# A change to a kernel

A Trainium2 kernel in raw Bass. Each change is traced through the code before it is run; then its result is given, and at the end why.

## The inputs

From the reference program:

~~~python
kernel_name = 'mk_xattn_ffn_d1_seqx_r8_7290b5'
~~~

The reference program's inputs, by name, type and shape:

~~~text
x: float32 [64, 64, 128]
ctx_1024: float32 [64, 64, 128]
L0_xattn_ln_g: float32 [128]
L0_xattn_ln_b: float32 [128]
L0_xattn_cln_g: float32 [128]
L0_xattn_cln_b: float32 [128]
L0_xattn_Wq: float32 [128, 1024]
L0_xattn_Wkv: float32 [128, 128]
L0_xattn_Wo: float32 [1024, 128]
L0_xattn_Wff1: float32 [128, 1024]
L0_xattn_Wff2: float32 [512, 128]
L0_ffn_ln1_g: float32 [128]
L0_ffn_ln1_b: float32 [128]
L0_ffn_ln2_g: float32 [128]
L0_ffn_ln2_b: float32 [128]
L0_ffn_wq: float32 [128, 128]
L0_ffn_bq: float32 [128]
L0_ffn_wk: float32 [128, 128]
L0_ffn_bk: float32 [128]
L0_ffn_wv: float32 [128, 128]
L0_ffn_bv: float32 [128]
L0_ffn_wo: float32 [128, 128]
L0_ffn_bo: float32 [128]
L0_ffn_gate_w: float32 [128, 8]
L0_ffn_gate_b: float32 [8]
L0_ffn_w1: float32 [8, 128, 512]
L0_ffn_b1: float32 [8, 512]
L0_ffn_w2: float32 [8, 512, 128]
L0_ffn_b2: float32 [8, 128]
~~~

## The kernel

This version passes the check below. Parts that the changes do not touch are left out, as marked.

~~~python
from contextlib import ExitStack
import concourse.bass as bass
from concourse import mybir
from concourse.alu_op_type import AluOpType as ALU
F32 = mybir.dt.float32
I32 = mybir.dt.int32
ACT = mybir.ActivationFunctionType
AX_X = mybir.AxisListType.X
P = 128
SEQ = 64
PER_TILE = P // SEQ
TILES = 4
GT = TILES * P
GB = GT // SEQ
HEADS = 16
HP = HEADS // 2
D1 = 64
D2 = P // HEADS
FF = 512
FC = FF // P
EXPERTS = 8
BLOCK = 256
BA = BLOCK // P
WIDE = 128
EPS = 1e-5
SCALE1 = float(D1) ** -0.5
SCALE2 = float(D2) ** -0.5
LN_G, LN_B, CLN_G, CLN_B, LN1_G, LN1_B, LN2_G, LN2_B, BQ, BK = range(10)
EW1, EW2, EB1, EB2, EN = 0, FF, FF + FC * P, FF + FC * P + FC, FF + FC * P + FC + P
RN, RT, RI, ROW = 0, P, 2 * P, 2 * P + 1
SLOTS = 4
def psum_uses(attn1, attn2, prepare, route):
    uses = []
    if attn1:
        uses += ["K", "V"]
    if attn2:
        uses += ["Y"]
    if route:
        uses += ["R"]
    if attn1:
        uses += [f"Q{h}" for h in range(HP)]
    for p in range(TILES):
        if attn1 and p:
            uses += [f"o1a{p - 1}", f"o1b{p - 1}"]
        if attn2 and p == 0:
            uses += ["H", "k2", "q2", "v2a", "v2b"]
        if attn1:
            uses += [f"fh{p}", f"fg{p}"]
        if attn2 and p:
            uses += [f"o2{p - 1}"]
    if attn1:
        uses += [f"o1a{TILES - 1}", f"o1b{TILES - 1}"]
    if attn1:
        uses += ["W"]
    if attn2:
        uses += [f"o2{TILES - 1}", "O", "P"]
    if prepare:
        uses += ["X", "C"]
    if attn2:
        uses += ["G", "L"]
    placed, bank = [], 0
    for name in uses:
        placed.append((name, bank))
        if not (attn1 and name in (f"o2{TILES - 1}", "O")):
            bank = 1 - bank
    return placed
MIDDLE_VECTOR_STEPS = 41
class Step:
    def __init__(self, g, attn1, attn2, prepare, route, before):
        self.g, self.attn1, self.attn2, self.prepare, self.route = g, attn1, attn2, prepare, route
        self.uses = psum_uses(attn1, attn2, prepare, route)
        self.used = [before(0), before(1)]
    def bank(self, name):
        return dict(self.uses)[name]
    def full(self, name):
        bank = self.bank(name)
        return self.used[bank] + [n for n, b in self.uses if b == bank].index(name) + 1
    def item1(self, p):
        return TILES * self.g + p
    def item2(self, p):
        return TILES * (self.g - 1) + p
def wait(engine, semaphore, value):
    if isinstance(value, int) and value <= 0:
        return
    engine.wait_ge(semaphore, value)
def build(nc, x, ctx_in, wq1, wk1, wv1, wo1, wff1, wff2, wq2, wk2, wv2, wo2, vectors, bv, bo, gate_w,
          gate_b, experts, out):
    tokens = x.shape[0]
    groups = tokens // GT
    tiles = tokens // P
    blocks = tokens // BLOCK + EXPERTS - 1
    room = tokens + BLOCK
    idle_at = EXPERTS * room
    sorted_in = nc.dram_tensor("sorted_in", [idle_at + BLOCK, ROW], F32, kind="Internal").ap()
    es = ExitStack()
    with es:
        def sb(name, shape, dt=F32):
            return es.enter_context(nc.sbuf_tensor(name, shape, dt))
        def ps(name, shape):
            return es.enter_context(nc.psum_tensor(name, shape, F32))
        def sem(name):
            return es.enter_context(nc.semaphore(name))
        wq1_s = sb("wq1_s", [P, HEADS * D1])
        wk1_s = sb("wk1_s", [P, 2, D1])
        wv1_s = sb("wv1_s", [P, D1])
        wo1_s = sb("wo1_s", [P, HP, P])
        wff1_s = sb("wff1_s", [P, 2 * FF])
        wff2_s = sb("wff2_s", [P, FC, P])
        wq2_s = sb("wq2_s", [P, P])
        wk2_s = sb("wk2_s", [P, P])
        wv2_s = sb("wv2_s", [P, P])
        wo2_s = sb("wo2_s", [P, P])
        vec = sb("vec", [P, 10])
        bv_s = sb("bv_s", [P, P])
        bo_s = sb("bo_s", [P, P])
        gw_s = sb("gw_s", [P, WIDE])
        gb_s = sb("gb_s", [P, EXPERTS])
        ident = sb("ident", [P, P])
        head_mask = sb("head_mask", [P, HEADS])
        below = sb("below", [P, P])
        ones = sb("ones", [P, 256])
        first_wins = sb("first_wins", [P, EXPERTS])
        starts = sb("starts", [P, blocks])
        room_at = sb("room_at", [P, EXPERTS])
        filling = sb("filling", [P, BA, ROW])
        ints = sb("ints", [P, EXPERTS + blocks], I32)
        ints_at = sb("ints_at", [P, EXPERTS], I32)
        ints_id = sb("ints_id", [P, TILES + BA], I32)
        x_s = sb("x_s", [P, tiles, P])
        expert_all = sb("expert_all", [P, EXPERTS, EN])
        c_s = expert_all[:].rearrange("p e n -> p (e n)")[:, 0:tiles * P].rearrange("p (t d) -> p t d", t=tiles)
        apart = -(-tiles * P // EN)
        xh = sb("xh", [P, TILES, P])
        ch = sb("ch", [P, TILES, P])
        xnT = sb("xnT", [P, GT])
        cnT = sb("cnT", [P, GT])
        kblock = sb("kblock", [P, GB, 2, SEQ])
        vblock = sb("vblock", [P, GB, 2, D1])
        qT = sb("qT", [P, HP, GT])
        oT = sb("oT", [P, HP, GT])
        tanh_g = sb("tanh_g", [P, GT])
        ffT = sb("ffT", [P, FC, GT])
        prob1 = sb("prob1", [P, HEADS, SEQ])
        prob2 = sb("prob2", [P, HEADS, SEQ])
        pT1 = sb("pT1", [P, HP, P])
        pT2 = sb("pT2", [P, HP, P])
        yT = sb("yT", [P, GT])
        x1 = sb("x1", [P, TILES, P])
        z = sb("z", [P, TILES, P])
        hn = sb("hn", [P, TILES, P])
        hnT = sb("hnT", [P, GT])
        q2T = sb("q2T", [P, GT])
        k2T = sb("k2T", [P, GT])
        v2block = sb("v2block", [P, GB, HP + WIDE // (PER_TILE * 2 * D2) - 1, 2, D2])
        kspread = sb("kspread", [P, 2, PER_TILE, HEADS, SEQ])
        o2 = sb("o2", [P, TILES, P])
        o2T = q2T
        h2T = hnT
        max1 = sb("max1", [P, HEADS])
        max2 = sb("max2", [P, HEADS])
        sum1 = sb("sum1", [P, HEADS])
        sum2 = sb("sum2", [P, HEADS])
        inv1 = sb("inv1", [P, HEADS])
        inv2 = sb("inv2", [P, HEADS])
        rows_out = sb("rows_out", [P, TILES, ROW])
        logits = sb("logits", [P, TILES, EXPERTS])
        chosen_wide = sb("chosen_wide", [P, WIDE])
        chosen = chosen_wide[:, 0:TILES * EXPERTS].rearrange("p (t e) -> p t e", t=TILES)
        lmax = sb("lmax", [P, TILES])
        rank_count = sb("rank_count", [P, 2, TILES, EXPERTS])
        next_at = sb("next_at", [P, TILES + 1, EXPERTS])
        spots = sb("spots", [P, TILES, EXPERTS])
        position = sb("position", [P, TILES])
        position_i = sb("position_i", [P, TILES], I32)
        filling_at = sb("filling_at", [P, EXPERTS], I32)
        rows_of = sb("rows_of", [P, EXPERTS])
        padded = sb("padded", [P, EXPERTS])
        padded_end = sb("padded_end", [P, EXPERTS])
        compare = sb("compare", [P, EXPERTS, blocks])
        compare_b = sb("compare_b", [P, blocks, EXPERTS])
        jumps = sb("jumps", [P, blocks, EXPERTS])
        block_expert = sb("block_expert", [P, blocks])
        block_expert_i = sb("block_expert_i", [P, blocks], I32)
        block_at = sb("block_at", [P, blocks])
        block_at_i = sb("block_at_i", [P, blocks], I32)
        token_i = sb("token_i", [P, SLOTS, BA], I32)
        stat, mv, var, rstd, shift_n = ({which: sb(f"{name}_{which}", [P, n] + rest)
                                         for which, n in (("rows", TILES), ("next", 2 * TILES))}
                                        for name, rest in (("stat", [6]), ("mv", [2]), ("var", []), ("rstd", []),
                                                           ("shift", [])))
        minus_half = sb("minus_half", [P, 2 * TILES])
        carrier = sb("carrier", [P, 1])
        def from_buffer(buffer, at, shape):
            names = "abcd"[:len(buffer.shape) - 1]
            flat = buffer[:].rearrange(f"p {' '.join(names)} -> p ({' '.join(names)})")
            if len(shape) == 1:
                return flat[:, at:at + shape[0]]
            return flat[:, at:at + shape[0] * shape[1]].rearrange("p (a b) -> p a b", a=shape[0])
        expert_w = [from_buffer(oT, i * EN, [EN]) for i in range(SLOTS - 1)] + [from_buffer(kspread, 0, [EN])]
        block_rows = [from_buffer(qT, i * BA * ROW, [BA, ROW]) for i in range(SLOTS)]
        y_rows = [from_buffer(qT, SLOTS * BA * ROW + i * BLOCK, [BA, P]) for i in range(SLOTS)]
        blockT = [from_buffer(kspread, EN + i * BLOCK, [BLOCK]) for i in range(2)]
        mid = [from_buffer(ffT, i * FC * BLOCK, [FC, BLOCK]) for i in range(2)]
        score1 = ps("score1", [P, HEADS, SEQ])
        score2 = ps("score2", [P, HEADS, SEQ])
        transposed = ps("transposed", [P, HP, P])
        shared = [ps(f"shared{i}", [P, GT]) for i in range(2)]
        weights_in = sem("weights_in")
        rows0_in = sem("rows0_in")
        rows_in = sem("rows_in")
        filled = sem("filled")
        const_step = sem("const_step")
        const_ready = sem("const_ready")
        half_w = sem("half_w")
        var_ready = sem("var_ready")
        rstd_ready = sem("rstd_ready")
        next_var_ready = sem("next_var_ready")
        next_rstd_ready = sem("next_rstd_ready")
        next_shift_ready = sem("next_shift_ready")
        x_once = sem("x_once")
        next_rows = sem("next_rows")
        dve_done = sem("dve_done")
        bank_full = [sem(f"bank_full{i}") for i in range(2)]
        bank_free = [sem(f"bank_free{i}") for i in range(2)]
        score1_full = sem("score1_full")
        score1_free = sem("score1_free")
        exp1_done = sem("exp1_done")
        inv1_ready = sem("inv1_ready")
        prob1_ready = sem("prob1_ready")
        score2_full = sem("score2_full")
        score2_free = sem("score2_free")
        exp2_done = sem("exp2_done")
        inv2_ready = sem("inv2_ready")
        prob2_ready = sem("prob2_ready")
        tr_full = sem("tr_full")
        tr_free = sem("tr_free")
        tanh_done = sem("tanh_done")
        hn_ready = sem("hn_ready")
        spread_ready = sem("spread_ready")
        h2_ready = sem("h2_ready")
        chosen_ready = sem("chosen_ready")
        positions_ready = sem("positions_ready")
        filling_at_ready = sem("filling_at_ready")
        blocks_ready = sem("blocks_ready")
        scattered = sem("scattered")
        experts_in = sem("experts_in")
        block_in = [sem(f"block_in{i}") for i in range(SLOTS)]
        block_turned = sem("block_turned")
        block_T = sem("block_T")
        expert_w_ready = sem("expert_w_ready")
        mid_full = sem("mid_full")
        mid_ready = sem("mid_ready")
        y_full = sem("y_full")
        rest_ready = sem("rest_ready")
        y_ready = sem("y_ready")
        out_stored = [sem(f"out_stored{i}") for i in range(SLOTS)]
        FIRST = dict(attn1=True, attn2=False, prepare=True, route=False)
        SECOND = dict(attn1=True, attn2=True, prepare=True, route=False)
        MID = dict(attn1=True, attn2=True, prepare=True, route=True)
        LAST = dict(attn1=True, attn2=True, prepare=False, route=True)
        DRAIN = dict(attn1=False, attn2=True, prepare=False, route=True)
        ROUTE = dict(attn1=False, attn2=False, prepare=False, route=True)
        def in_bank(kind, b):
            return sum(bank == b for _, bank in psum_uses(**kind))
        def first_step():
            return Step(0, before=lambda b: 1, **FIRST)
        def second_step():
            return Step(1, before=lambda b: 1 + in_bank(FIRST, b), **SECOND)
        def at_middle(g, b):
            return 1 + in_bank(FIRST, b) + in_bank(SECOND, b) + (g - 2) * in_bank(MID, b)
        def middle_step(g):
            return Step(g, before=lambda b: at_middle(g, b), **MID)
        def last_step():
            return Step(groups - 1, before=lambda b: at_middle(groups - 1, b), **LAST)
        def drain_step():
            return Step(groups, before=lambda b: at_middle(groups - 1, b) + in_bank(LAST, b), **DRAIN)
        def route_step():
            return Step(groups + 1, before=lambda b: at_middle(groups - 1, b) + in_bank(LAST, b)
                        + in_bank(DRAIN, b), **ROUTE)
        def wait_read(engine, s, name):
            engine.wait_ge(bank_free[s.bank(name)], s.full(name))
        def group_rows(rows, g):
            return rows[:, bass.ds(g * TILES, TILES), :] if not isinstance(g, int) else \
                rows[:, g * TILES:(g + 1) * TILES, :]
        def run_pipeline(engine, body):
            body(first_step())
            body(second_step())
            with engine.Fori(2, groups - 1) as g:
                body(middle_step(g))
            body(last_step())
            body(drain_step())
            body(route_step())
        def transposes_before(s):
            if isinstance(s.g, int) and s.g == 0:
                return 0
            return TILES + (s.g - 1) * 2 * TILES
        tr_order = {}
        for kind, (a1, a2) in (("first", (True, False)), ("mid", (True, True)), ("drain", (False, True))):
            order = []
            for p in range(TILES):
                if a2 and p:
                    order.append(("2", p - 1))
                if a1:
                    order.append(("1", p))
            if a2:
                order.append(("2", TILES - 1))
            tr_order[(a1, a2)] = order
        def tr_index(s, which, p):
            return transposes_before(s) + tr_order[(s.attn1, s.attn2)].index((which, p))
        def mid_bank(slot, c):
            return (score1, score2)[slot][:].rearrange("p h j -> p (h j)")[:, c * BLOCK:(c + 1) * BLOCK]
        block = es.enter_context(nc.Block())
        WEIGHTS_IN = 16 * 16
        def for_blocks(engine, run):
            for s in range(SLOTS):
                run(s, s, 1)
            with engine.Fori(1, blocks // SLOTS) as i:
                for slot in range(SLOTS):
                    run(SLOTS * i + slot, slot, i + 1)
            for s in range(blocks // SLOTS * SLOTS, blocks):
                run(s, s % SLOTS, s // SLOTS + 1)
        def put_filling(engine, some):
            engine.wait_ge(filling_at_ready, 1)
            for e in some:
                at = engine.value_load(filling_at[0:1, e:e + 1], min_val=0, max_val=idle_at - BLOCK)
                engine.dma_start(sorted_in[bass.ds(at, BLOCK), :].rearrange("(p a) d -> p a d", p=P),
                                 filling[:]).then_inc(filled, 16)
        @block.sync
        def _(sp):
            xv = x.rearrange("(t p) d -> p t d", p=P)
            cv = ctx_in.rearrange("(t p) d -> p t d", p=P)
            sp.dma_start(x_s[:, 0:TILES, :], xv[:, 0:TILES, :]).then_inc(rows0_in, 16)
            sp.dma_start(c_s[:, 0:TILES, :], cv[:, 0:TILES, :]).then_inc(rows0_in, 16)
            sp.dma_start(vec[:], vectors).then_inc(weights_in, 16)
            for half in range(2):
                sp.dma_start(wk1_s[:, half, :], wk1).then_inc(weights_in, 16)
            sp.dma_start(wv1_s[:], wv1).then_inc(weights_in, 16)
            sp.dma_start(wq1_s[:], wq1).then_inc(weights_in, 16)
            sp.dma_start(wff1_s[:], wff1).then_inc(weights_in, 16)
            sp.dma_start(wff2_s[:], wff2.rearrange("(c p) n -> p c n", p=P)).then_inc(weights_in, 16)
            sp.dma_start(wo1_s[:], wo1.rearrange("(c p) n -> p c n", p=P)).then_inc(weights_in, 16)
            for to, of in ((wq2_s, wq2), (wk2_s, wk2), (wv2_s, wv2), (wo2_s, wo2)):
                sp.dma_start(to[:], of).then_inc(weights_in, 16)
            sp.wait_ge(const_ready, 1)
            sp.dma_start(gw_s[:, 0:EXPERTS], gate_w).then_inc(weights_in, 16)
            for to, of in ((bv_s, bv), (bo_s, bo), (gb_s, gate_b)):
                sp.dma_start(to[:], of.partition_broadcast(P)).then_inc(weights_in, 16)
            sp.dma_start(x_s[:, TILES:, :], xv[:, TILES:, :]).then_inc(rows_in, 16)
            sp.dma_start(c_s[:, TILES:, :], cv[:, TILES:, :]).then_inc(rows_in, 16)
            sp.dma_start(sorted_in[idle_at:idle_at + BLOCK, :].rearrange("(p a) d -> p a d", p=P), filling[:]).then_inc(
                filled, 16)
            sp.dma_start(expert_all[:, apart:, :], experts[apart:].rearrange("e p n -> p e n")).then_inc(experts_in, 16)
            sp.wait_ge(next_rows, 2 * groups)
            sp.dma_start(expert_all[:, 0:apart, :], experts[0:apart].rearrange("e p n -> p e n")).then_inc(
                experts_in, 16)
            def load_block(s, slot, nth):
                wait(sp, y_ready, s - SLOTS + 1)
                at = sp.value_load(block_at_i[0:1, bass.ds(s, 1)], min_val=0, max_val=idle_at)
                sp.dma_start(block_rows[slot], sorted_in[bass.ds(at, BLOCK), :].rearrange(
                    "(p a) d -> p a d", p=P)).then_inc(block_in[slot], 16)
            put_filling(sp, range(0, EXPERTS, 2))
            sp.wait_ge(blocks_ready, 1)
            sp.wait_ge(scattered, 16 * tiles)
            sp.wait_ge(filled, 16 * (1 + EXPERTS))
            for_blocks(sp, load_block)
            for slot in range(SLOTS):
                sp.wait_ge(out_stored[slot], 16 * BA * len(range(slot, blocks, SLOTS)))
        @block.gpsimd
        def _(pool):
            steps = [0]
            def step(ins):
                steps[0] += 1
                ins.then_inc(const_step, 1)
                pool.wait_ge(const_step, steps[0])
            nc.gpsimd.memset(ident[:], 0.0)
            nc.gpsimd.memset(head_mask[:], 1.0)
            nc.gpsimd.memset(kblock[:], 0.0)
            nc.gpsimd.memset(vblock[:], 0.0)
            nc.gpsimd.memset(v2block[:], 0.0)
            nc.gpsimd.memset(ones[:], 1.0)
            nc.gpsimd.memset(minus_half[:], -0.5)
            nc.gpsimd.memset(filling[:], 0.0)
            nc.gpsimd.memset(chosen_wide[:], 0.0)
            nc.gpsimd.memset(gw_s[:], 0.0)
            step(nc.gpsimd.memset(below[:], 1.0))
            step(nc.gpsimd.affine_select(out=ident[:], in_=ident[:], compare_op=ALU.not_equal, fill=1.0,
                                         base=0, pattern=[[-1, P]], channel_multiplier=1))
            step(nc.gpsimd.affine_select(out=head_mask[:], in_=head_mask[:], compare_op=ALU.is_ge, fill=0.0,
                                         base=0, pattern=[[-D2, HEADS]], channel_multiplier=1))
            step(nc.gpsimd.affine_select(out=head_mask[:], in_=head_mask[:], compare_op=ALU.is_ge, fill=0.0,
                                         base=D2 - 1, pattern=[[D2, HEADS]], channel_multiplier=-1))
            step(nc.gpsimd.affine_select(out=below[:], in_=below[:], compare_op=ALU.is_gt, fill=0.0,
                                         base=0, pattern=[[1, P]], channel_multiplier=-1))
            nc.gpsimd.iota(ints[:, 0:EXPERTS], pattern=[[-1, EXPERTS]], base=EXPERTS, channel_multiplier=0)
            nc.gpsimd.iota(ints[:, EXPERTS:], pattern=[[BLOCK, blocks]], base=0, channel_multiplier=0)
            nc.gpsimd.iota(ints_at[:], pattern=[[room, EXPERTS]], base=0, channel_multiplier=0)
            nc.gpsimd.iota(ints_id[:, 0:TILES], pattern=[[P, TILES]], base=-GT, channel_multiplier=1)
            step(nc.gpsimd.iota(ints_id[:, TILES:], pattern=[[1, BA]], base=tokens, channel_multiplier=BA))
            nc.gpsimd.tensor_copy(first_wins[:], ints[:, 0:EXPERTS])
            nc.gpsimd.tensor_copy(starts[:], ints[:, EXPERTS:])
            nc.gpsimd.tensor_copy(room_at[:], ints_at[:])
            nc.gpsimd.tensor_copy(next_at[:, 0, :], ints_at[:])
            nc.gpsimd.tensor_copy(rows_out[:, :, RI], ints_id[:, 0:TILES])
            nc.gpsimd.tensor_copy(filling[:, :, RI], ints_id[:, TILES:]).then_inc(const_ready, 1)
            def spread(s, p):
                for b in range(PER_TILE):
                    at = (PER_TILE * p + b) * SEQ
                    ins = nc.gpsimd.tensor_tensor(
                        kspread[:, p % 2, b], k2T[:, None, at:at + SEQ].to_broadcast([P, HEADS, SEQ]),
                        head_mask[:, :, None].to_broadcast([P, HEADS, SEQ]), ALU.mult)
                ins.then_inc(spread_ready, 1)
            def normalise(prob, inv, inv_ready, count, ready):
                pool.wait_ge(inv_ready, count + 1)
                nc.gpsimd.tensor_tensor(prob[:], prob[:], inv[:, :, None].to_broadcast([P, HEADS, SEQ]),
                                        ALU.mult).then_inc(ready, 1)
            def inverse_root(which, n, ready, count, done):
                pool.wait_ge(ready, count)
                nc.gpsimd.tensor_tensor(rstd[which][:, 0:n], var[which][:, 0:n], minus_half[:, 0:n],
                                        ALU.pow).then_inc(done, 1)
            for turn, n in ((1, 2 * TILES), (2, TILES)):
                inverse_root("next", n, next_var_ready, turn, next_rstd_ready)
            def scatter(s):
                for t in range(TILES):
                    nc.gpsimd.indirect_dma_start(
                        out=sorted_in, out_offset=bass.IndirectOffsetOnAxis(ap=position_i[:, t:t + 1], axis=0),
                        in_=rows_out[:, t, :], in_offset=None).then_inc(scattered, 16)
            def body(s):
                if not (s.attn1 or s.attn2):
                    pool.wait_ge(positions_ready, groups)
                    scatter(s)
                    return
                if s.attn2:
                    for turn in (1, 2):
                        inverse_root("rows", TILES, var_ready, 3 * (s.g - 1) + turn, rstd_ready)
                    wait_read(pool, s, "k2")
                    spread(s, 0)
                for p in range(TILES):
                    if s.attn2 and p:
                        normalise(prob2, inv2, inv2_ready, s.item2(p - 1), prob2_ready)
                    if s.prepare and p in (1, 3):
                        inverse_root("next", 2 * TILES if p == 1 else TILES, next_var_ready,
                                     2 * (s.g + 1) + (p + 1) // 2, next_rstd_ready)
                    if s.route and p == 1:
                        pool.wait_ge(positions_ready, s.g - 1)
                    if s.attn1:
                        normalise(prob1, inv1, inv1_ready, s.item1(p), prob1_ready)
                    if s.route and p == 1:
                        scatter(s)
                    if s.attn2 and p + 1 < TILES:
                        if p:
                            pool.wait_ge(score2_full, s.item2(p - 1) + 1)
                        spread(s, p + 1)
                if s.attn2:
                    normalise(prob2, inv2, inv2_ready, s.item2(TILES - 1), prob2_ready)
                    inverse_root("rows", TILES, var_ready, 3 * s.g, rstd_ready)
            run_pipeline(pool, body)
            def block_out(s, slot, nth):
                pool.wait_ge(block_in[slot], 16 * nth)
                pool.wait_ge(expert_w_ready, s + 1)
                wait(pool, y_ready, s)
                rest = block_rows[slot][:, :, RT:RT + P]
                nc.gpsimd.tensor_tensor(rest, rest, expert_w[slot][:, None, EB2:EB2 + P].to_broadcast([P, BA, P]),
                                        ALU.add).then_inc(rest_ready, 1)
                if not (isinstance(s, int) and s == 0):
                    store(s - 1, (slot - 1) % SLOTS)
            def store(s, slot):
                for a in range(BA):
                    nc.gpsimd.indirect_dma_start(
                        out=out, out_offset=bass.IndirectOffsetOnAxis(ap=token_i[:, slot, a:a + 1], axis=0),
                        in_=y_rows[slot][:, a, :], in_offset=None, bounds_check=tokens - 1,
                        oob_is_err=False).then_inc(out_stored[slot], 16)
            for_blocks(pool, block_out)
            pool.wait_ge(y_ready, blocks)
            store(blocks - 1, (blocks - 1) % SLOTS)
        @block.scalar
        def _(act):
            def take(s, name):
                act.wait_ge(bank_full[s.bank(name)], s.full(name))
                return shared[s.bank(name)]
            def affine(to, bank, gain, bias):
                return nc.scalar.activation(to[:], bank[:], ACT.Identity, bias=vec[:, bias:bias + 1],
                                            scale=vec[:, gain:gain + 1])
            def free(s, name, ins):
                ins.then_inc(bank_free[s.bank(name)], 1)
            def copy_out(which, to, s, p):
                act.wait_ge(tr_full, tr_index(s, which, p) + 1)
                nc.scalar.copy(to[:, 0:HP // 2, :], transposed[:, 0:HP // 2, :])
                nc.scalar.copy(to[:, HP // 2:, :], transposed[:, HP // 2:, :]).then_inc(tr_free, 1)
            def out1(s, p):
                for b in range(PER_TILE):
                    bank = take(s, f"o1{'ab'[b]}{p}")
                    at = p * P + b * SEQ
                    free(s, f"o1{'ab'[b]}{p}",
                         nc.scalar.copy(oT[:, :, at:at + SEQ], bank[:].rearrange("p (h i) -> p h i", h=HP)))
            def out2(s, p):
                bank = take(s, f"o2{p}")[:, 0:PER_TILE * P].rearrange("p (h b c) -> p h b c", h=HP, b=PER_TILE)
                to = o2[:, p, :].rearrange("p (h c) -> p h c", h=HP)
                nc.scalar.copy(to[0:SEQ], bank[0:SEQ, :, 0, :])
                free(s, f"o2{p}", nc.scalar.copy(to[SEQ:P], bank[SEQ:P, :, 1, :]))
            def normed(src, dst, at):
                for t in range(TILES):
                    last = nc.scalar.activation(dst[:, t, :], src[:, t, :], ACT.Identity,
                                                bias=shift_n["next"][:, at + t:at + t + 1],
                                                scale=rstd["next"][:, at + t:at + t + 1])
                return last
            def next_once(g):
                act.wait_ge(next_shift_ready, 2 * g + 1)
                normed(group_rows(x_s, g), xh, 0).then_inc(x_once, 1)
            def next_context(g):
                normed(group_rows(c_s, g), ch, TILES).then_inc(next_rows, 1)
            def next_twice(g):
                act.wait_ge(next_shift_ready, 2 * g + 2)
                normed(xh, xh, 0).then_inc(next_rows, 1)
# ... lines 514 to 522 left out
            def route_in(s):
                bank = take(s, "R")[:, 0:2 * WIDE].rearrange("p (w n) -> p w n", w=2)
                free(s, "R", nc.scalar.copy(rank_count[:].rearrange("p w t e -> p w (t e)"),
                                            bank[:, :, 0:TILES * EXPERTS]))
# ... lines 527 to 586 left out
            def expert_weights(s, slot):
                wait(act, y_ready, s - SLOTS + 1)
                e = act.value_load(block_expert_i[0:1, bass.ds(s, 1)], min_val=0, max_val=EXPERTS - 1)
                nc.scalar.copy(expert_w[slot], expert_all[:, bass.ds(e, 1), :].rearrange("p e n -> p (e n)")).then_inc(
                    expert_w_ready, 1)
            def turned_in(s, slot):
                act.wait_ge(block_turned, s + 1)
                nc.scalar.activation(blockT[slot % 2], shared[0][:, 0:BLOCK], ACT.Identity,
                                     bias=vec[:, LN2_B:LN2_B + 1], scale=vec[:, LN2_G:LN2_G + 1]).then_inc(block_T, 1)
            def block_ahead(s, slot, nth):
                if not (isinstance(s, int) and s >= blocks - 1):
                    turned_in(s + 1, (slot + 1) % SLOTS)
                if not (isinstance(s, int) and s >= blocks - 2):
                    expert_weights(s + 2, (slot + 2) % SLOTS)
# ... lines 601 to 607 left out
        def _(dve):
            count = {"base": 0, "n": 0}
            def step(ins):
                count["n"] += 1
                ins.then_inc(dve_done, 1)
                dve.wait_ge(dve_done, count["base"] + count["n"])
            def statistics(which, tiles_of_rows, ready, count):
                for t, rows in enumerate(tiles_of_rows):
                    last = nc.vector.bn_stats(stat[which][:, t, :], rows)
                step(last)
                nc.vector.memset(carrier[:], 0.0)
                for t in range(len(tiles_of_rows)):
                    last = nc.vector.bn_aggr(mv[which][:, t, :], stat[which][:, t, :])
                step(last)
                n = len(tiles_of_rows)
                nc.vector.tensor_scalar(var[which][:, 0:n], mv[which][:, 0:n, 1], EPS, None, ALU.add).then_inc(ready, 1)
                dve.wait_ge(ready, count)
            def tiles_in(rows):
                return [rows[:, t, :] for t in range(TILES)]
            def norm(src, dst, count):
                statistics("rows", tiles_in(src), var_ready, count)
                dve.wait_ge(rstd_ready, count)
                for t in range(TILES):
                    last = nc.vector.tensor_scalar(dst[:, t, :], src[:, t, :], mv["rows"][:, t, 0:1],
                                                   rstd["rows"][:, t:t + 1], ALU.subtract, ALU.mult)
                return last
            def next_shift(n, count):
                dve.wait_ge(next_rstd_ready, count)
                nc.vector.scalar_tensor_tensor(out=shift_n["next"][:, 0:n], in0=mv["next"][:, 0:n, 0], scalar=-1.0,
                                               in1=rstd["next"][:, 0:n], op0=ALU.mult,
                                               op1=ALU.mult).then_inc(next_shift_ready, 1)
                dve.wait_ge(next_shift_ready, count)
            def next_first(g):
                statistics("next", tiles_in(group_rows(x_s, g)) + tiles_in(group_rows(c_s, g)), next_var_ready,
                           2 * g + 1)
            def next_second(g):
                dve.wait_ge(x_once, g + 1)
                dve.wait_ge(next_rows, 2 * g + 1)
                statistics("next", tiles_in(xh), next_var_ready, 2 * g + 2)
            def less_max(score, mx, prob, free_sem):
                step(nc.vector.reduce_max(mx[:], score[:], AX_X))
                nc.vector.tensor_tensor(prob[:], score[:], mx[:, :, None].to_broadcast([P, HEADS, SEQ]),
                                        ALU.subtract).then_inc(free_sem, 1)
            def invert_sum(prob, sm, inv, ready):
                step(nc.vector.reduce_sum(sm[:], prob[:], AX_X))
                nc.vector.reciprocal(inv[:], sm[:]).then_inc(ready, 1)
# ... lines 654 to 662 left out
            def values2_in(s):
                for half, name in enumerate(("v2a", "v2b")):
                    dve.wait_ge(bank_full[s.bank(name)], s.full(name))
                    bank = shared[s.bank(name)][:].rearrange("p (b h c d) -> p b h c d", b=GB // 2, h=HP, c=2)
                    bias = bv_s[:].rearrange("p (h c d) -> p h c d", h=HP, c=2)
                    to = v2block[:, half * GB // 2:(half + 1) * GB // 2, 0:HP]
                    for c in range(2):
                        rows = slice(c * SEQ, (c + 1) * SEQ)
                        for b in range(GB // 2):
                            last = nc.vector.tensor_tensor(to[rows, b, :, c, :], bank[rows, b, :, c, :],
                                                           bias[rows, :, c, :], ALU.add)
                    last.then_inc(bank_free[s.bank(name)], 1)
            def choose():
                over = lmax[:, :, None].to_broadcast([P, TILES, EXPERTS])
                step(nc.vector.reduce_max(lmax[:], logits[:], AX_X))
                step(nc.vector.tensor_tensor(chosen, logits[:], over, ALU.is_equal))
                step(nc.vector.tensor_tensor(chosen, chosen, first_wins[:, None, :].to_broadcast([P, TILES, EXPERTS]),
                                             ALU.mult))
                step(nc.vector.reduce_max(lmax[:], chosen, AX_X))
                nc.vector.tensor_tensor(chosen, chosen, over, ALU.is_equal).then_inc(chosen_ready, 1)
            def positions(s):
                wait_read(dve, s, "R")
                dve.wait_ge(chosen_ready, s.g - 1)
                for t in range(TILES):
                    step(nc.vector.tensor_tensor(next_at[:, t + 1], next_at[:, t], rank_count[:, 1, t], ALU.add))
                step(nc.vector.tensor_tensor(spots[:], next_at[:, 0:TILES], rank_count[:, 0], ALU.add))
                step(nc.vector.tensor_tensor(spots[:], spots[:], chosen, ALU.mult))
                step(nc.vector.reduce_sum(position[:], spots[:], AX_X))
                nc.vector.tensor_copy(position_i[:], position[:]).then_inc(positions_ready, 1)
                step(nc.vector.tensor_copy(next_at[:, 0], next_at[:, TILES]))
            def body(s):
# ... lines 694 to 708 left out
                for p in range(TILES):
                    if s.attn1:
                        dve.wait_ge(score1_full, s.item1(p) + 1)
                        less_max(score1, max1, prob1, score1_free)
                        dve.wait_ge(exp1_done, s.item1(p) + 1)
                        invert_sum(prob1, sum1, inv1, inv1_ready)
# ... lines 715 to 729 left out
                    if s.attn2:
                        dve.wait_ge(score2_full, s.item2(p) + 1)
                        less_max(score2, max2, prob2, score2_free)
                        dve.wait_ge(exp2_done, s.item2(p) + 1)
                        invert_sum(prob2, sum2, inv2, inv2_ready)
# ... lines 735 to 740 left out
                if s.attn2:
# ... lines 742 to 749 left out
                    dve.wait_ge(h2_ready, s.g)
                    step(nc.vector.tensor_scalar(rows_out[:, :, RI], rows_out[:, :, RI], float(GT), None, ALU.add))
                    nc.vector.tensor_tensor(rows_out[:, :, RT:RT + P], x1[:], z[:], ALU.add)
                    dve.wait_ge(bank_full[s.bank("L")], s.full("L"))
# ... lines 754 to 775 left out
            step(nc.vector.reduce_sum(padded[:], compare[:], AX_X))
            step(nc.vector.tensor_scalar(padded[:], padded[:], float(BLOCK), None, ALU.mult))
            step(nc.vector.tensor_tensor_scan(padded_end[:], ones[:, 0:EXPERTS], padded[:], 0.0, ALU.mult, ALU.add))
            step(nc.vector.tensor_tensor(compare_b[:], padded_end[:, None, :].to_broadcast([P, blocks, EXPERTS]),
# ... lines 780 to 802 left out
            def output(s, slot):
                dve.wait_ge(rest_ready, s + 1)
                dve.wait_ge(y_full, s + 1)
                nc.vector.tensor_tensor(y_rows[slot], shared[1][:, 0:BLOCK].rearrange("p (a d) -> p a d", a=BA),
                                        block_rows[slot][:, :, RT:RT + P], ALU.add).then_inc(y_ready, 1)
            for_blocks(dve, experts_mid)
            output(blocks - 1, (blocks - 1) % SLOTS)
        @block.tensor
        def _(pe):
            def claim(s, name):
                b = s.bank(name)
                wait(pe, bank_free[b], s.full(name) - 1)
                return shared[b]
            def done(s, name, ins):
                ins.then_inc(bank_full[s.bank(name)], 1)
            def turn(bank, rows):
                for t in range(TILES):
                    last = nc.tensor.transpose(bank[:, t * P:(t + 1) * P], rows[:, t, :], ident[:])
                return last
            def mm(to, lhsT, rhs, start=True, stop=True):
                return nc.tensor.matmul(to, lhsT, rhs, start=start, stop=stop)
            def rows_twice(to, T, b, w):
                for half in range(2):
                    last = mm(to[half * SEQ:(half + 1) * SEQ], T[:, b * SEQ:(b + 1) * SEQ], w)
                return last
            def scores1(s, p):
                wait(pe, score1_free, s.item1(p))
                for h in range(HP):
                    for b in range(PER_TILE):
                        at = p * P + b * SEQ
                        last = mm(score1[b * SEQ:(b + 1) * SEQ, 2 * h:2 * h + 2, :], qT[:, h, at:at + SEQ],
                                  kblock[:, PER_TILE * p + b])
                last.then_inc(score1_full, 1)
            def scores2(s, p):
                wait(pe, score2_free, s.item2(p))
                pe.wait_ge(spread_ready, s.item2(p) + 1)
                for half in range(2):
                    for b in range(PER_TILE):
                        at = p * P + b * SEQ
                        hs = slice(half * HEADS // 2, (half + 1) * HEADS // 2)
                        last = mm(score2[b * SEQ:(b + 1) * SEQ, hs, :], q2T[:, at:at + SEQ],
                                  kspread[:, p % 2, b, hs, :])
                last.then_inc(score2_full, 1)
            def turn_probs(which, s, p):
                prob, ready, item = (prob1, prob1_ready, s.item1(p)) if which == "1" else \
                    (prob2, prob2_ready, s.item2(p))
                pe.wait_ge(ready, item + 1)
                wait(pe, tr_free, tr_index(s, which, p))
                for h in range(HP):
                    last = nc.tensor.transpose(transposed[:, h, :], prob[:, 2 * h:2 * h + 2, :], ident[:])
                last.then_inc(tr_full, 1)
            def values1(s, p):
                pe.wait_ge(tr_free, tr_index(s, "1", p) + 1)
                for b in range(PER_TILE):
                    name = f"o1{'ab'[b]}{p}"
                    bank = claim(s, name)
                    done(s, name, mm(bank[:], vblock[:, PER_TILE * p + b], pT1[:, :, b * SEQ:(b + 1) * SEQ]))
            def values2(s, p):
                pe.wait_ge(tr_free, tr_index(s, "2", p) + 1)
                bank = claim(s, f"o2{p}")
                own = PER_TILE * 2 * D2
                for h in range(HP):
                    last = mm(bank[:, h * own:h * own + WIDE], pT2[:, h, :],
                              v2block[:, PER_TILE * p:PER_TILE * (p + 1), h:h + WIDE // own].rearrange(
                                  "p b h c d -> p h b (c d)"))
                done(s, f"o2{p}", last)
# ... lines 869 to 874 left out
            def body(s):
# ... lines 876 to 905 left out
                def project2():
                    pe.wait_ge(hn_ready, s.g)
                    done(s, "H", turn(claim(s, "H"), hn))
                    wait_read(pe, s, "H")
                    done(s, "k2", mm(claim(s, "k2")[:], wk2_s[:], hnT[:]))
                    done(s, "q2", mm(claim(s, "q2")[:], wq2_s[:], hnT[:]))
                    for half, name in enumerate(("v2a", "v2b")):
                        bank = claim(s, name)
                        for b in range(GB // 2):
                            last = rows_twice(bank[:, b * P:(b + 1) * P], hnT, half * GB // 2 + b, wv2_s[:])
                        done(s, name, last)
                for p in range(TILES):
# ... lines 918 to 923 left out
                    if s.attn1:
                        for name, at in ((f"fh{p}", 0), (f"fg{p}", FF)):
                            done(s, name, mm(claim(s, name)[:], wff1_s[:, at + p * P:at + (p + 1) * P], xnT[:]))
                    if s.attn2 and p:
                        turn_probs("2", s, p - 1)
# ... lines 929 to 941 left out
                def w_part(chunks):
                    if s.attn1:
                        for c in chunks:
                            lhsT, rhs = (wff2_s[:, c, :], ffT[:, c, :]) if c < FC else \
                                (wo1_s[:, c - FC, :], oT[:, c - FC, :])
                            last = mm(shared[s.bank("W")][:], lhsT, rhs, start=(c == 0), stop=(c == FC + HP - 1))
                        if chunks[-1] == FC + HP - 1:
                            done(s, "W", last)
# ... lines 950 to 983 left out
            def turn_block(s, slot, nth):
                pe.wait_ge(block_in[slot], 16 * nth)
                wait(pe, block_T, s)
                for a in range(BA):
                    last = nc.tensor.transpose(shared[0][:, a * P:(a + 1) * P], block_rows[slot][:, a, RN:RN + P],
                                               ident[:])
                last.then_inc(block_turned, 1)
            def output(s, slot):
                wait(pe, y_ready, s)
                w = expert_w[slot]
                for a in range(BA):
                    for c in range(FC):
                        if a == 0:
                            pe.wait_ge(mid_ready, FC * s + c + 1)
                        last = mm(shared[1][:, a * P:(a + 1) * P], mid[slot % 2][:, c, a * P:(a + 1) * P],
                                  w[:, EW2 + c * P:EW2 + (c + 1) * P], start=(c == 0), stop=(c == FC - 1))
                last.then_inc(y_full, 1)
# ... lines 1001 to 1016 left out
def kernel(**inputs):
# ... lines 1018 to 1039 left out
    for name, v in laid.items():
        v = np.ascontiguousarray(v)
        arrays[f"in_{name}"] = v
        args.append(nc.dram_tensor(f"in_{name}", v.shape, mybir.dt.from_np(v.dtype), kind="ExternalInput").ap())
    args.append(nc.dram_tensor("out_x", arrays["in_x"].shape, F32, kind="ExternalOutput").ap())
# ... lines 1045 to 1048 left out
~~~

## The check

Each version is built for the chip and then run in the instruction-level simulator with its race detector on. The run must end, and the outputs must be finite and agree with the reference within bounds. A version can fail by a data race, a semaphore race, a deadlock, NaN or inf, wrong values, a read of memory that it has not written, or a refusal by the build. The simulator fills memory that was never written with NaN and refuses most reads of bytes that still belong to an earlier tile.

## Change 1, to the kernel above

~~~diff
--- before.py
+++ after.py
@@ -19,7 +19,7 @@
 FF = 512
 FC = FF // P
 EXPERTS = 8
-BLOCK = 256
+BLOCK = 128
 BA = BLOCK // P
 WIDE = 128
 EPS = 1e-5
@@ -308,7 +308,8 @@
         def tr_index(s, which, p):
             return transposes_before(s) + tr_order[(s.attn1, s.attn2)].index((which, p))
         def mid_bank(slot, c):
-            return (score1, score2)[slot][:].rearrange("p h j -> p (h j)")[:, c * BLOCK:(c + 1) * BLOCK]
+            at = c // 2 * GT + c % 2 * BLOCK
+            return (score1, score2)[slot][:].rearrange("p h j -> p (h j)")[:, at:at + BLOCK]
         block = es.enter_context(nc.Block())
         WEIGHTS_IN = 16 * 16
         def for_blocks(engine, run):
~~~

### Trace

1. Hunks.
   - Hunk 1: `BLOCK` goes from 256 to 128, so `BA` goes from 2 to 1. This reaches `blocks`, `room`, `idle_at`, `sorted_in`, `filling`, `starts`, `ints`, `ints_id`, `compare`, `compare_b`, `jumps`, `block_*`, `token_i`, the views `block_rows`, `y_rows`, `blockT`, `mid`, and the counts of `out_stored`.
   - Hunk 2: `mid_bank` places chunk c at `c // 2 * GT + c % 2 * BLOCK` inside `score1` or `score2`.

2. `mid_bank` offsets. `score1` holds 16*64 = 1024 fp32, which is two banks of 512. Old offsets were 0, 256, 512, 768: chunks 0 and 1 in the first bank, 2 and 3 in the second. New offsets are 0, 128, 512, 640, each 128 wide. The pairs are disjoint, none crosses 512, and the last ends at 768. Did the bank of any chunk change? No: 0,0,1,1 as before. A plain `c * BLOCK` would have put all four chunks in one bank; the `c // 2 * GT` term prevents it. By the Trainium skill's PSUM page, engines must be kept apart by bank and quadrant. The waits around the mid matmuls are left out, but the chunk-to-bank map they guard is unchanged.

3. Overlays, in fp32 elements.
   - `qT` has 4096. `block_rows[i]` starts at i*257, ending at 1028. `y_rows[i]` starts at 1028 + i*128, ending at 1540. Disjoint.
   - `oT`: 3*1156 = 3468 of 4096, unchanged.
   - `kspread`: `expert_w[3]` takes 0..1156, and `blockT` 1156..1284 and 1284..1412, of 4096.
   - `ffT`: `mid` at 0..512 and 512..1024, of 2048.
   All of these end sooner than the old views.

4. Does the number of blocks suffice? The worst sum of ceil(count/128) is tokens/128 + 7, exactly `tokens // BLOCK + EXPERTS - 1`. One expert may hold all tokens, plus 128 filling rows: `room = tokens + BLOCK` covers it. Filling writes 128 rows after the count, at least up to the padded end, so every row of a used block is written. The idle block at `idle_at` has its own 128 rows, filled by the sync DMA.

5. Loop boundaries. `block_ahead` skips its tail only for an integer s, so in the `Fori` the last s must have s+2 < blocks. Tokens come in groups of 512, so tokens/128 is a multiple of 4 and blocks % 4 = 3. For example, with 4096 tokens blocks = 39: the loop runs i = 1..8, s = 4..35, and 35+2 = 37 is valid. The tail is s = 36, 37, 38 with slots 0, 1, 2. The last store uses (39-1)%4 = 2. Trips at s = 0..3 are static, with nth = 1. A middle trip at i = 5 runs s = 20..23 with nth = 6, so `block_in[slot]` waits 96 after six loads of 16.

6. Semaphore counts. `store` issues BA = 1 scatter per block, adding 16. The final wait is `16 * BA * len(range(slot, blocks, SLOTS))`: slot 3 of 39 blocks has 9, hence 144, which matches. `block_turned`, `y_full`, `y_ready` and `rest_ready` count blocks, and `mid_ready` counts FC per block; none depends on BA. `filled` reaches 16*(1+8) by DMA count. The wait that protects `y_rows` reuse lies in left-out lines of `experts_mid`; it is not guessed at.

7. Token ids. `ints_id[:, TILES:]` is [P, 1] with pattern [[1, 1]], base tokens, multiplier 1: ids tokens..tokens+127. All exceed `bounds_check=tokens - 1`, so filling rows are dropped. The copy to `filling[:, :, RI]` is [P, 1] on both sides. `load_block` views 128 rows as [128, 1, 257], which matches `block_rows`.

8. PE in the expert phase. `turn_block` makes one transpose into `shared[0][:, 0:128]`, and `turned_in` reads `0:BLOCK`, the same columns. `output` runs a = 0 only, with c = 0..3 waiting on `mid_ready`. `start` at c = 0 opens one group in `shared[1]`, and DVE reads exactly 0:128. No unwritten column is read.

9. Space. Arrays with a blocks axis take about 120 bytes per block: 3*32 for compares and jumps, 24 for the rest. With 4096 tokens the growth is 16*120 = 1920 bytes, less 1028 from `filling`, 16 from `token_i` and 4 from `ints_id`. The itemised total is roughly 200 KB against about 208 KiB, more than 5 KiB clear. 8192 tokens would already have exceeded the limit before the change.

10. Weighing. The block table arithmetic and parts of `one_block`, `experts_mid` and `kernel` are unseen, and a literal there could break. Printed uses scale by `BLOCK` or `BA`. The riskiest new access is the mid write in PSUM, closed by `at = c // 2 * GT + c % 2 * BLOCK`. The forecast is a pass.

Verdict before the run: it passes the check (chance of passing: 88 in 100).

### Result

The version passed the check.

## Why change 1 passed

A near version failed with a data race:

~~~text
PsumBankConflict: PSUM bank conflict (core 0): DVE READ(score1) and the earlier PE WRITE(score1) both use PSUM bank 0, partitions 0-31, and nothing orders them: the earlier instruction is PE instruction #2254 and engine DVE is only synchronized with PE instructions through #2252.
Prior Instruction I-4754 :  PE Matmult out=[dt.float32@score1_set+384:[[1024, 128], [1, 128]]] in=[dt.float32@kspread_set+1156:[[4096, 128], [1, 128]], dt.float32@oT_set+384:[[4096, 128], [1, 128]]] start_tensor_calc=True stop_tensor_calc=True tile_size=(128, 128) tile_position=(0, 0)  update:S[mid_full]++1
[cut]
~~~

From that version to this one:

~~~diff
--- before.py
+++ after.py
@@ -309,5 +309,6 @@
             return transposes_before(s) + tr_order[(s.attn1, s.attn2)].index((which, p))
         def mid_bank(slot, c):
-            return (score1, score2)[slot][:].rearrange("p h j -> p (h j)")[:, c * BLOCK:(c + 1) * BLOCK]
+            at = c // 2 * GT + c % 2 * BLOCK
+            return (score1, score2)[slot][:].rearrange("p h j -> p (h j)")[:, at:at + BLOCK]
         block = es.enter_context(nc.Block())
         WEIGHTS_IN = 16 * 16
~~~

The easiest place to break was the placement of the four mid chunks in `score1` and `score2`. Each buffer has 16 × 64 = 1024 fp32 per partition, which is two 2 KiB banks of 512. At `BLOCK` = 256, offsets 0, 256, 512 and 768 put chunks 0 and 1 in one bank and 2 and 3 in the other. With `BLOCK` = 128, a plain `c * BLOCK` gives 0, 128, 256 and 384, all in the first bank.

The near version did that. Its message shows a PE write at `score1_set+384`, which is chunk 3, against a DVE read of `score1` in PSUM bank 0. DVE was synchronized only through PE #2252, and the write is #2254. Likely #2252 is chunk 1, so the waits admit a DVE read of the first pair while PE fills the second; those waits are in left-out lines.

`at = c // 2 * GT + c % 2 * BLOCK` gives 0, 128, 512 and 640, so the second pair is again in the other bank. The rule that two engines need an order within one bank and quadrant, even at disjoint columns, comes from the message and from the Trainium skill's PSUM page. The other resized views stay disjoint: in `qT` they end at 1540 of 4096, in `kspread` at 1412 of 4096, and in `ffT` at 1024 of 2048.

The trace in hindsight. The forecast was right. Step 2 decided it: it compared the chunk-to-bank map before and after, 0,0,1,1 both times, and named the plain `c * BLOCK` as the fault avoided.

Step 3 has one false sentence, "All of these end sooner than the old views": the `expert_w` views still end at 3468 in `oT` and 1156 in `kspread`, as its own word "unchanged" says.

Step 9's total recounts to 200716 bytes for the assumed 4096 tokens, against about 208 KiB.

Step 4 on filling, step 6 on `filled` and on the reuse of `y_rows`, and step 2 on the mid waits rest partly on left-out lines. The simulator pass settles them for the tested inputs only; nothing was run on a chip.

To carry over. When a block size that also sets offsets in a PSUM tensor shrinks, recompute which bank each chunk falls in, because waits made for pairs in separate banks stop being enough once all chunks share one.
